# A change to a kernel

A Trainium2 kernel in raw Bass. Each change is traced through the code before it is run; then its result is given, and at the end why.

## The inputs

From the reference program:

~~~python
kernel_name = 'mk_vit_tower_d2_tok_img512_r4_03a5ab'
~~~

The reference program's inputs, by name, type and shape:

~~~text
x: float32 [64, 3, 224, 224]
L0_tok_W_main: float32 [64, 768]
L0_tok_b_main: float32 [64]
L0_tok_W_sx: float32 [16, 768]
L0_tok_b_sx: float32 [16]
L0_tok_W_sy: float32 [16, 768]
L0_tok_b_sy: float32 [16]
L0_tok_ln_g: float32 [128]
L0_tok_ln_b: float32 [128]
L0_attn_A: float32 [128]
L0_attn_B: float32 [128, 128]
L0_attn_C: float32 [128, 128]
L0_attn_D: float32 [128, 128]
L0_attn_Wg: float32 [128, 128]
L0_attn_bias_h: float32 [128]
L0_attn_bias_y: float32 [128]
L0_ffn_W: float32 [7, 160, 160]
L0_ffn_b: float32 [7, 160]
L1_attn_W_ih: float32 [256, 128]
L1_attn_W_hh: float32 [256, 256]
L1_attn_b_ih: float32 [256]
L1_attn_b_hh: float32 [256]
L1_attn_W_out: float32 [128, 256]
L1_attn_b_out: float32 [128]
L1_ffn_W1: float32 [8, 128, 256]
L1_ffn_b1: float32 [8, 256]
L1_ffn_W2: float32 [8, 256, 128]
L1_ffn_b2: float32 [8, 128]
L1_ffn_Wg: float32 [128, 8]
L1_ffn_bg: float32 [8]
~~~

## The kernel

This version passes the check below. Parts that the changes do not touch are left out, as marked.

~~~python
from contextlib import ExitStack
import concourse.bass as bass
import numpy as np
from concourse import mybir
F32 = mybir.dt.float32
BF16 = mybir.dt.bfloat16
U32 = mybir.dt.uint32
I32 = mybir.dt.int32
ALU = mybir.AluOpType
ACT = mybir.ActivationFunctionType
AX = mybir.AxisListType
P = 128
B, SIDE, PATCH = 64, 14, 16
ROW = B * SIDE
HALF = ROW // 2
TILES = ROW // P
KC = 3 * PATCH * PATCH // P
PADDED = B * (SIDE + 1)
GROUP = 4
NE = 8
TOKENS = SIDE * ROW
TS = 256
MT = TS // P
CAP = TOKENS + TS
NTILES = (TOKENS + NE * (TS - 1)) // TS
WIDE = 2 * P + 4
WEXP = 4 * P + 4
NBUF = 8
NFIN = 4
NOWHERE = 60000.0
EPS = 1e-5
HSCALE = float(P) ** -0.5
SPANS = ((0, 4), (4, TILES))
V_TOKB, V_A, V_BH, V_BY, V_BO, NVEC = range(6)
LOOP = (2, 8)
LINKS = 21
POOL_LINKS = 10
PLAN = [
    ["e", "xp1", "d"],
    ["gates0", "tok_stats", "o0"],
    ["open0", "gates1"],
    ["open1", "o1", "n1", "project0a"],
    ["scan", "h4", "project0b"],
    ["h4_add", "y0", "y1", "h3n"],
    ["h1_stats", "h2", "keep0"],
    ["h2_add", "h4_stats", "xp2", "keep1", "z1n", "project0c", "project1a"],
    ["h2_stats", "xp3", "z5n", "project1b"],
    ["project1c"],
    ["z5", "z3n"],
    ["logits"],
# ... lines 51 to 53 left out
JOBS = {"e": (("e", 0), ("e", 1), 1), "gates0": (("sigmoid", 0), ("inputs", 0), 1),
# ... lines 55 to 59 left out
PER_ROW = {"e": 2, "sigmoid": 2, "inputs": 2, "o": 2, "h4": 2, "y": 2, "h2": 2, "d": 2, "z5": 2,
           "logits": 1, "z3": 2, "prefix": 1, "project0": 1, "project1": 1}
GENERAL = 4
class Row:
    def __init__(self, base, off):
        self.base, self.off, self.par = base, off, off % 2
    def valid(self):
        return not isinstance(self.base, int) or 0 <= self.base + self.off < SIDE
    def shift(self, by):
        return Row(self.base, self.off + by)
    def first(self):
        return isinstance(self.base, int) and self.base + self.off == 0
    def early(self):
        return isinstance(self.base, int) and self.base + self.off < 2
    def index(self):
        return self.base + self.off
    def count(self, per_row, n):
        return self.base * per_row + (self.off * per_row + n)
    def pair_count(self, per_row):
        if isinstance(self.base, int):
            return per_row * ((self.base + self.off) // 2 + 1)
        return self.base * (per_row // 2) + per_row * (self.off // 2 + 1)
def bank_turns():
    turns = []
    for name in (name for group in PLAN for name in group if name in JOBS):
        *jobs, off = JOBS[name]
        turns += [(kind, number, off) for kind, number in jobs]
    return turns
def bank_of(kind, job):
    return [t[:2] for t in TURNS].index((kind, job)) % GENERAL
TURNS = bank_turns()
def steps_of(group):
    first = group // 2 * 2 * GROUP
    return range(first + group % 2, min(SIDE, first + 2 * GROUP), 2)
def build(nc, x, w_tok, w_attn, vectors, rows_gb, w_ih, w_hh, w_out, b_rnn, w_gate, b_gate,
          ident, first_ids, triangle, experts, places, out):
    with ExitStack() as ctx:
        def sb(name, shape, dt=F32):
            return ctx.enter_context(nc.sbuf_tensor(name, shape, dt))
        def psum(name):
            return ctx.enter_context(nc.psum_tensor(name, [P, 512], F32))
        def sem(name):
            return ctx.enter_context(nc.semaphore(name))
# ... lines 103 to 127 left out
        zeros = sb("zeros", [P, PADDED])
        xs = [sb(f"xs{i}", [P, KC, ROW]) for i in range(2)]
        yp = [sb(f"yp{i}", [P, 1 + PADDED]) for i in range(2)]
        sh = [sb(f"sh{i}", [P, PADDED]) for i in range(2)]
        tok = [sb(f"tok{i}", [P, ROW]) for i in range(2)]
        tokT = sb("tokT", [P, TILES, P])
        h1 = [sb(f"h1_{i}", [P, TILES, P]) for i in range(2)]
        z1 = sb("z1", [P, TILES, P])
        z1f = sb("z1f", [P, ROW])
# ... lines 137 to 149 left out
        os_ = sb("os", [P, ROW])
        zh = [sb(f"zh{i}", [P, TILES, WIDE]) for i in range(2)]
        z5f = sb("z5f", [P, ROW])
        lg = sb("lg", [P, TILES, NE])
        lmax = sb("lmax", [P, TILES])
        onehot = sb("onehot", [P, TILES, NE])
        onehotb = sb("onehotb", [P, TILES * NE], BF16)
        place = sb("place", [P, TILES, NE])
        placef = sb("placef", [P, TILES])
        placeu = [sb(f"placeu{i}", [P, TILES], U32) for i in range(2)]
        pad = sb("pad", [P, MT, WIDE])
        tilex = sb("tilex", [1, NTILES, NE])
        tab = {n: t[0:1, 0:NTILES * NE].rearrange("p (t e) -> p t e", e=NE)
               for n, t in (("a", gate), ("b", inp))}
        row8 = {n: sb("row8_" + n, [1, NE]) for n in ("count", "tiles", "ends", "starts", "one")}
        row8i = sb("row8i", [1, NE], I32)
        tilef = {n: sb("tilef_" + n, [1, NTILES]) for n in ("place", "expert", "any")}
        tileu = {n: sb("tileu_" + n, [1, NTILES], U32) for n in ("place", "expert")}
        freeu = sb("freeu", [1, NE], U32)
        flat = [xs[i][:].rearrange("p k n -> p (k n)") for i in range(2)]
        rows = [flat[0][:, i * MT * WIDE:(i + 1) * MT * WIDE].rearrange("p (m f) -> p m f", f=WIDE)
                for i in range(NBUF)]
        wexp = [flat[1][:, i * WEXP:(i + 1) * WEXP] for i in range(NBUF)]
        after = NBUF * MT * WIDE
        fin = [flat[0][:, after + i * TS:after + (i + 1) * TS].rearrange("p (m f) -> p m f", f=P)
               for i in range(NFIN)]
        after = NBUF * WEXP
        hid = [flat[1][:, after + i * 2 * TS:after + (i + 1) * 2 * TS].rearrange(
            "p (m f) -> p m f", m=2) for i in range(2)]
        zt = [z1f[:, i * TS:(i + 1) * TS] for i in range(2)]
        yt = [ys[:, i * TS:(i + 1) * TS] for i in range(2)]
        fid = [sb(f"fid{i}", [P, MT], U32) for i in range(NFIN)]
        stats = {k: sb("stats_" + k, [P, TILES, 6]) for k in ("tok", "h1", "h2", "h4")}
        mv = {k: sb("mv_" + k, [P, TILES, 2]) for k in ("tok", "h1", "h2", "h4")}
        veps = {k: sb("veps_" + k, [P, TILES]) for k in ("tok", "h1", "h2", "h4", "h3")}
        minus_mean = {k: sb("minus_mean_" + k, [P, TILES]) for k in ("tok", "h1", "h2", "h4")}
        scale = {k: sb("scale_" + k, [P, TILES]) for k in ("tok", "h1", "h2", "h4", "h3")}
        shift = {k: sb("shift_" + k, [P, TILES]) for k in ("tok", "h1", "h2", "h4", "h3")}
        rstd = {k: sb("rstd_" + k, [P, TILES]) for k in ("h2", "h3")}
        one7, eps7 = sb("one7", [P, TILES]), sb("eps7", [P, TILES])
        scratch = sb("scratch", [P, 1])
        carrier = sb("carrier", [P, 3])
        bank = [psum(f"bank{i}") for i in range(GENERAL)]
        pbank = [psum(f"pbank{i}") for i in range(2)]
        rbank = [psum(f"rbank{i}") for i in range(2)]
        wtok_in = sem("wtok_in")
        weights_in = sem("weights_in")
        zeroed = sem("zeroed")
        consts_done = sem("consts_done")
        x_in = [sem("x_in0"), sem("x_in1")]
        shifts_in = [sem("shifts_in0"), sem("shifts_in1")]
        did = {p: sem("did_" + p) for p in PER_ROW}
        left = {p: sem("left_" + p) for p in PER_ROW}
        tok_done = sem("tok_done")
        stepped = sem("stepped")
        part_done = [sem(f"part_done{i}") for i in range(3)]
        rest_done = sem("rest_done")
        kept = sem("kept")
        clipped, decayed = sem("clipped"), sem("decayed")
        split_done = sem("split_done")
        bparts_in = sem("bparts_in")
        xp_done = sem("xp_done")
        v = {n: sem("v_" + n) for n in ("logits", "place")}
        moments_done = {k: sem("moments_" + k) for k in ("tok", "h1", "h2", "h4")}
        scaled = {k: sem("scaled_" + k) for k in ("tok", "h1", "h2", "h4")}
        affine = sem("affine")
        n1_done, z1_done, z3_done, h3_done, z5_done = (
            sem(n + "_done") for n in ("n1", "z1", "z3", "h3", "z5"))
        scattered = [sem("scattered0"), sem("scattered1")]
        ends_known, tables_done, pads_in = sem("ends_known"), sem("tables_done"), sem("pads_in")
        tile_in = [sem(f"tile_in{i}") for i in range(NBUF)]
        t_z, t_zt, t_h, t_hid, t_hid1, t_y, t_yt, t_o, t_fin = (
            sem("t_" + n) for n in ("z", "zt", "h", "hid", "hid1", "y", "yt", "o", "fin"))
        out_done = [sem(f"out_done{i}") for i in range(NFIN)]
        scan_done = sem("scan_done")
        dve_chain, pool_chain = sem("dve_chain"), sem("pool_chain")
        t_ids = sem("t_ids")
        t_carried = sem("t_carried")
        scratched = sem("scratched")
        carried = sem("carried")
        def wv(i):
            return vec[:, i:i + 1]
        def slot(eng, s, piece, before_step):
            for j, group in enumerate(PLAN):
                if s.valid():
                    before_step(s, j)
                for name in group:
                    piece(s, name)
        def all_slots(eng, piece, step, before=lambda: None, steady=lambda: None):
            for n in range(-4, LOOP[0] + 1):
                slot(eng, Row(0, n), piece, step)
            before()
            with eng.Fori(LOOP[0], LOOP[1] - 1, 2) as base:
                for n in range(2):
                    slot(eng, Row(base, n + 1), piece, step)
                steady()
            for n in range(LOOP[1] + 1, SIDE + 1):
                slot(eng, Row(0, n), piece, step)
        def write_pads(eng, some):
            eng.wait_ge(ends_known, 1)
            for e in some:
                at = eng.value_load(freeu[0:1, e:e + 1], min_val=0, max_val=NE * CAP - TS)
                eng.dma_start(places[bass.ds(at, TS), :].rearrange("(p m) f -> p m f", m=MT),
                              pad[:]).then_inc(pads_in, 16)
        block = ctx.enter_context(nc.Block())
        @block.sync
        def _(sp):
            sp.dma_start(wtok[:], w_tok).then_inc(wtok_in, 16)
            sp.dma_start(xs[0][:], x[0]).then_inc(x_in[0], 16)
            for dst, src in [(wattn, w_attn), (vec, vectors), (gb, rows_gb), (wih, w_ih),
                             (whh, w_hh), (wout, w_out), (brow, b_rnn), (wgate, w_gate),
                             (bgate, b_gate), (eye, ident), (ids, first_ids), (tri32, triangle)]:
                sp.dma_start(dst[:], src).then_inc(weights_in, 16)
            sp.dma_start(xs[1][:], x[1]).then_inc(x_in[1], 16)
            sp.wait_ge(split_done, 1)
            for i in range(3):
                sp.dma_start(bparts[i:i + 1, :], bsplit[0:1, i, :]).then_inc(bparts_in, 16)
            sp.wait_ge(consts_done, 1)
            def piece(s, name):
                if name == "xp1":
                    nxt = s.shift(5)
                    if nxt.valid() and not nxt.early():
                        sp.wait_ge(did["project1"], nxt.count(1, -1))
                        sp.dma_start(xs[nxt.par][:], x[nxt.index()]).then_inc(x_in[nxt.par], 16)
                if name == "finish_tok":
                    f, nxt = s.shift(3), s.shift(4)
                    if f.valid():
                        dst, mine = sh[f.par], yp[f.par]
                        if nxt.valid():
                            sp.wait_ge(left["project1"], nxt.count(1, 1))
                        if f.first():
                            sp.dma_start(dst[112:128, :], zeros[0:16, :]).then_inc(shifts_in[0], 16)
                        s_in = shifts_in[f.par]
                        sp.dma_start(dst[64:80, 0:PADDED - 1], mine[80:96, 2:]).then_inc(s_in, 16)
                        sp.dma_start(dst[80:96, :], mine[64:80, 0:PADDED]).then_inc(s_in, 16)
                        below = yp[nxt.par][112:128, 1:] if nxt.valid() else zeros[0:16, :]
                        sp.dma_start(dst[96:112, :], below).then_inc(s_in, 16)
                        if nxt.valid():
                            if not f.first():
                                sp.wait_ge(tok_done, f.count(1, 0))
                            sp.dma_start(sh[nxt.par][112:128, :], mine[96:112, 1:])\
                                .then_inc(shifts_in[nxt.par], 16)
            all_slots(sp, piece, lambda s, j: None)
            write_pads(sp, range(0, NE, 2))
            sp.wait_ge(pads_in, 16 * NE)
            for i in range(2):
                sp.wait_ge(scattered[i], 16 * TILES * SIDE // 2)
            sp.wait_ge(tables_done, 1)
            def load(t, i, first):
                if not first:
                    sp.wait_ge(t_fin, t - NBUF + 1)
                at = sp.value_load(tileu["place"][0:1, bass.ds(t, 1)], min_val=0,
                                   max_val=NE * CAP - TS)
                sp.dma_start(rows[i][:], places[bass.ds(at, TS), :].rearrange(
                    "(p m) f -> p m f", m=MT)).then_inc(tile_in[i], 16)
                e = sp.value_load(tileu["expert"][0:1, bass.ds(t, 1)], min_val=0, max_val=NE - 1)
                sp.dma_start(wexp[i][:], experts[bass.ds(e, 1), :, :].rearrange(
                    "e p w -> (e p) w")).then_inc(tile_in[i], 16)
            for i in range(NBUF):
                load(i, i, True)
            with sp.Fori(NBUF, NTILES - NBUF + 1, NBUF) as t:
                for i in range(NBUF):
                    load(t + i, i, False)
        @block.tensor
        def _(pe):
            pe.wait_ge(wtok_in, 16)
            def claim(s, name, job):
                t = [turn[:2] for turn in TURNS].index((name, job))
                before = [(s, b) for b in range(t - GENERAL, -1, -GENERAL)]
                before += [(s.shift(-1), b) for b in reversed(range(len(TURNS)))
                           if b % GENERAL == t % GENERAL]
                for at, b in before:
                    p, j, off = TURNS[b]
                    if at.shift(off).valid():
                        pe.wait_ge(left[p], at.shift(off).count(PER_ROW[p], j + 1))
                        break
                return bank[t % GENERAL]
            def transposes(s, r, name, src):
                for c, (a, b) in enumerate(SPANS):
                    dst = claim(s, name, c)
                    for m in range(a, b):
                        ins = pe.transpose(dst[:, (m - a) * P:(m - a + 1) * P], src(m), eye[:])
                    ins.then_inc(did[name], 1)
            def piece(s, name):
                u, w, v_, d = s.shift(1), s.shift(-1), s.shift(4), s.shift(2)
                if name.startswith("project") and v_.valid():
                    c, part = int(name[7]), "abc".index(name[8])
                    if part == 0 and not v_.first():
                        pe.wait_ge(left[name[:8]], v_.count(1, 0))
                    if part == 0 and c == 0:
                        pe.wait_ge(x_in[v_.par], v_.pair_count(16))
                    for k in range(part * KC // 3, (part + 1) * KC // 3):
                        ins = pe.matmul(pbank[c][:, 0:HALF], wtok[:, k, :],
                                        xs[v_.par][:, k, c * HALF:(c + 1) * HALF],
                                        start=(k == 0), stop=(k == KC - 1))
                    if part == 2:
                        ins.then_inc(did[name[:8]], 1)
                if name == "d" and d.valid():
                    if d.first():
                        pe.wait_ge(weights_in, 16 * 12)
                        pe.wait_ge(consts_done, 1)
                        pe.wait_ge(bparts_in, 48)
                    pe.wait_ge(tok_done, d.count(1, 1))
                    transposes(s, d, "d", lambda m: tok[d.par][:, m * P:(m + 1) * P])
                if name.startswith("xp"):
                    inputs_of_group(s if name != "xp0" else u, int(name[2]))
                if name == "e" and u.valid():
                    pe.wait_ge(z1_done, u.count(1, 1))
                    transposes(s, u, "e", lambda m: z1[:, m, :])
                if name in ("gates0", "gates1") and u.valid():
                    c = int(name[5])
                    pe.wait_ge(left["e"], u.count(2, 2))
                    for i, kind in enumerate(("sigmoid", "inputs")):
                        dst = claim(s, kind, c)
                        pe.matmul(dst[:, 0:HALF], wattn[:, i, :],
                                  z1f[:, c * HALF:(c + 1) * HALF], start=True, stop=True)\
                            .then_inc(did[kind], 1)
                if name in ("y0", "y1") and u.valid():
                    c = int(name[1])
                    dst = claim(s, "y", c)
                    pe.matmul(dst[:, 0:HALF], wattn[:, 3, :], z1f[:, c * HALF:(c + 1) * HALF],
                              start=True, stop=False)
                    if c == 0:
                        pe.wait_ge(scan_done, u.count(1, 1))
                    pe.matmul(dst[:, 0:HALF], wattn[:, 2, :],
                              hs[u.par][:, c * HALF:(c + 1) * HALF],
                              start=False, stop=True).then_inc(did["y"], 1)
                if name == "h2" and u.valid():
                    pe.wait_ge(left["y"], u.count(2, 2))
                    transposes(s, u, "h2", lambda m: ys[:, m * P:(m + 1) * P])
                if name == "z3" and u.valid():
# ... lines 381 to 392 left out
                if name == "h4" and w.valid():
                    pe.wait_ge(left["o"], w.count(2, 2))
                    transposes(s, w, "h4", lambda m: os_[:, m * P:(m + 1) * P])
                if name == "z5" and w.valid():
                    pe.wait_ge(z5_done, w.count(1, 1))
                    transposes(s, w, "z5", lambda m: zh[w.par][:, m, 0:P])
                if name == "logits" and w.valid():
                    pe.wait_ge(left["z5"], w.count(2, 2))
                    dst = claim(s, name, 0)
                    for m in range(TILES):
# ... lines 403 to 420 left out
            def inputs_of_group(r, g):
# ... lines 422 to 425 left out
                if g == 0:
                    pe.wait_ge(left["z3"], r.count(2, 2))
                if not r.first() or g >= 2:
                    pe.wait_ge(kept, r.count(4, g - 1))
# ... lines 430 to 439 left out
            def step(s, j):
# ... lines 441 to 443 left out
                for part in range(3):
                    pe.wait_ge(part_done[part], s.count(SIDE, j))
                    for m in range(2):
                        for k in range(2):
# ... lines 448 to 455 left out
            def turn(t, i, z, mid, y):
# ... lines 457 to 473 left out
                if y:
                    k = (i + 1) % 2
                    pe.wait_ge(t_yt, t)
                    if y != "first":
                        pe.wait_ge(t_fin, t - 2)
                    for m in range(MT):
                        ins = pe.transpose(rbank[k][:, m * P:(m + 1) * P],
# ... lines 481 to 500 left out
        def _(act):
            act.wait_ge(weights_in, 16 * 12)
            act.wait_ge(zeroed, 1)
            def leave(r, name, job, dst, src, func=ACT.Identity, **kw):
                act.wait_ge(did[name], r.count(PER_ROW[name], job + 1))
                nc.scalar.activation(dst, src, func, **kw).then_inc(left[name], 1)
            def turn_bank(name, job):
                return bank[bank_of(name, job)]
            def leave_transposes(r, name, dst):
                for c, (a, b) in enumerate(SPANS):
                    leave(r, name, c, dst(a, b), turn_bank(name, c)[:, 0:(b - a) * P])
            def normalise(dst, src, key):
                for m in range(TILES):
                    ins = nc.scalar.activation(dst[:, m, 0:P], src[:, m, :], ACT.Identity,
                                               bias=shift[key][:, m:m + 1],
                                               scale=scale[key][:, m:m + 1])
                return ins
            def piece(s, name):
                u, w, v_, d = s.shift(1), s.shift(-1), s.shift(4), s.shift(2)
                if name.startswith("project") and name[8] == "c" and v_.valid():
                    c, name = int(name[7]), name[:8]
                    src = pbank[c]
                    act.wait_ge(did[name], v_.count(1, 1))
                    if c == 0 and not v_.early():
                        act.wait_ge(tok_done, v_.count(1, -1))
                        act.wait_ge(shifts_in[(v_.par + 1) % 2], v_.shift(-1).pair_count(64) - 48)
                        act.wait_ge(did["d"], v_.count(2, -2))
                    nc.scalar.activation(tok[v_.par][0:64, c * HALF:(c + 1) * HALF],
                                         src[0:64, 0:HALF], ACT.Identity, bias=vec[0:64, 0:1])
                    dst = yp[v_.par][64:128, 1:].rearrange("p (b j) -> p b j", j=SIDE + 1)[
                        :, c * B // 2:(c + 1) * B // 2, 0:SIDE]
                    nc.scalar.activation(dst, src[64:128, 0:HALF].rearrange(
                        "p (b j) -> p b j", j=SIDE), ACT.Identity).then_inc(left[name], 1)
                if name == "d" and d.valid():
                    leave_transposes(d, "d", lambda a, b: tokT[:, a:b, :])
# ... lines 536 to 561 left out
                if name == "n1" and d.valid():
                    act.wait_ge(scaled["tok"], d.count(1, 1))
                    normalise(h1[d.par], tokT, "tok").then_inc(n1_done, 1)
                if name == "z1n" and d.valid():
                    act.wait_ge(scaled["h1"], d.count(1, 1))
                    if not d.first():
                        act.wait_ge(did["e"], d.count(2, 0))
                    normalise(z1, h1[d.par], "h1").then_inc(z1_done, 1)
                if name == "z3n" and u.valid():
                    act.wait_ge(scaled["h2"], u.count(1, 1))
# ... lines 572 to 574 left out
                if name == "h3n" and s.valid():
                    if not s.early():
                        act.wait_ge(left["h4"], s.count(2, -2))
                    normalise(h3[s.par], h2, "h2").then_inc(h3_done, 1)
                if name == "z5n" and w.valid():
# ... lines 580 to 590 left out
                if name == "z5" and w.valid():
                    leave_transposes(w, "z5", lambda a, b: z5f[:, a * P:b * P])
            all_slots(act, piece, lambda s, j: None)
            write_pads(act, range(1, NE, 2))
            def tile_z(t, n, first):
                act.wait_ge(t_z, t + 1)
                if not first:
                    act.wait_ge(t_h, 2 * (t - 1))
                nc.scalar.activation(zt[n % 2][:], bank[n % 2][:, 0:TS], ACT.Identity)\
                    .then_inc(t_zt, 1)
            def tile_rest(t, i, first):
                act.wait_ge(t_h, 2 * t + 1)
                if not first:
                    act.wait_ge(t_y, t - 1)
                nc.scalar.activation(hid[i % 2][:, 0, :], pbank[0][:, 0:TS], ACT.Relu,
                                     bias=wexp[i][:, 4 * P:4 * P + 1]).then_inc(t_hid, 1)
                act.wait_ge(t_y, t + 1)
                if not first:
                    act.wait_ge(t_o, t - 1)
                nc.scalar.activation(yt[i % 2][:], bank[2 + i % 2][:, 0:TS], ACT.Identity,
                                     bias=wexp[i][:, 4 * P + 2:4 * P + 3]).then_inc(t_yt, 1)
            tile_z(0, 0, True)
            for t in range(NBUF):
                tile_z(t + 1, t + 1, t + 1 < 2)
                tile_rest(t, t, t < 2)
            with act.Fori(NBUF, NTILES - 2 * NBUF + 1, NBUF) as t:
                for i in range(NBUF):
                    tile_z(t + i + 1, i + 1, False)
                    tile_rest(t + i, i, False)
            for t in range(NTILES - NBUF, NTILES):
                if t + 1 < NTILES:
                    tile_z(t + 1, t + 1, False)
                tile_rest(t, t % NBUF, False)
        @block.gpsimd
        def _(pool):
            links = [0]
            def link(ins, s):
                links[0] += 1
                ins.then_inc(pool_chain, 1)
                if isinstance(s.base, int):
                    pool.wait_ge(pool_chain, links[0])
                else:
                    pool.wait_ge(pool_chain, (s.base - LOOP[0]) * POOL_LINKS + links[0])
            links_before = [0]
            def steady():
                turns = (LOOP[1] - LOOP[0]) // 2
                assert links[0] - links_before[0] == 2 * POOL_LINKS, links[0] - links_before[0]
                links[0] += (turns - 1) * 2 * POOL_LINKS
            pool.wait_ge(weights_in, 16 * 12)
            pool.wait_ge(consts_done, 1)
            def carry(cell=0, count=carried):
                nc.gpsimd.tensor_tensor(carrier[:, cell:cell + 1], carrier[:, 2:3],
                                        carrier[:, 2:3], ALU.add).then_inc(count, 1)
            def small(dst, a, b, op):
                return nc.gpsimd.tensor_tensor(dst[:], a[:], b[:], op)
            def scale_and_shift(s, r, key):
                pool.wait_ge(moments_done[key], r.count(1, 1))
                link(small(scale[key], veps[key], minus_half, ALU.pow), s)
                small(shift[key], minus_mean[key], scale[key], ALU.mult).then_inc(scaled[key], 1)
            def piece(s, name):
                u, w, d = s.shift(1), s.shift(-1), s.shift(2)
                if name == "tok_stats" and d.valid():
                    scale_and_shift(s, d, "tok")
                if name == "n1" and d.valid():
                    g = gb[:, 0, :].unsqueeze(1).broadcast_to([P, TILES, P])
                    b = gb[:, 1, :].unsqueeze(1).broadcast_to([P, TILES, P])
                    pool.wait_ge(n1_done, d.count(1, 1))
                    mine = h1[d.par][:]
                    nc.gpsimd.tensor_tensor(mine, mine, g, ALU.mult).then_inc(affine, 1)
                    pool.wait_ge(affine, d.count(2, 1))
                    nc.gpsimd.tensor_tensor(mine, mine, b, ALU.add).then_inc(affine, 1)
                if name == "h1_stats" and d.valid():
                    scale_and_shift(s, d, "h1")
                if name == "h2_stats" and u.valid():
                    pool.wait_ge(moments_done["h2"], u.count(1, 1))
                    link(small(rstd["h2"], veps["h2"], minus_half, ALU.pow), s)
                    link(small(scale["h2"], rstd["h2"], one7, ALU.add), s)
                    link(small(veps["h3"], scale["h2"], scale["h2"], ALU.mult), s)
                    link(nc.gpsimd.tensor_tensor(veps["h3"][:], veps["h3"][:], mv["h2"][:, :, 1],
                                                 ALU.mult), s)
                    link(small(veps["h3"], veps["h3"], eps7, ALU.add), s)
                    link(small(rstd["h3"], veps["h3"], minus_half, ALU.pow), s)
                    link(small(scale["h3"], scale["h2"], rstd["h3"], ALU.mult), s)
                    small(shift["h2"], minus_mean["h2"], rstd["h2"], ALU.mult)
                    small(shift["h3"], minus_mean["h2"], scale["h3"], ALU.mult)\
                        .then_inc(scaled["h2"], 1)
                if name == "h4_stats" and w.valid():
                    scale_and_shift(s, w, "h4")
                if name == "place" and w.valid():
                    pool.wait_ge(v["place"], w.count(1, 1))
                    carry()
                    for m in range(TILES):
                        nc.gpsimd.indirect_dma_start(
                            places, bass.IndirectOffsetOnAxis(ap=placeu[w.par][:, m:m + 1], axis=0),
                            zh[w.par][:, m, :], None, bounds_check=NE * CAP - 1,
                            oob_is_err=False).then_inc(scattered[w.par], 16)
            all_slots(pool, piece, lambda s, j: None,
                      lambda: links_before.append(links_before.pop() + links[0]), steady)
            def tile_out(t, i):
                pool.wait_ge(t_fin, t + 1)
                if not isinstance(t, int) or t:
                    pool.wait_ge(t_carried, t)
                carry(1, t_carried)
                for m in range(MT):
                    nc.gpsimd.indirect_dma_start(
                        out, bass.IndirectOffsetOnAxis(ap=fid[i % NFIN][:, m:m + 1], axis=0),
                        fin[i % NFIN][:, m, :], None, bounds_check=TOKENS - 1,
                        oob_is_err=False).then_inc(out_done[i % NFIN], 16)
            for t in range(NBUF):
                tile_out(t, t)
            with pool.Fori(NBUF, NTILES - NBUF + 1, NBUF) as t:
                for i in range(NBUF):
                    tile_out(t + i, i)
            for i in range(NFIN):
                pool.wait_ge(out_done[i], 16 * MT * NTILES // NFIN)
        @block.vector
        def _(dve):
            links = [0]
            def link(ins, s=Row(0, 0)):
                links[0] += 1
                ins.then_inc(dve_chain, 1)
                if isinstance(s.base, int):
                    dve.wait_ge(dve_chain, links[0])
                else:
                    dve.wait_ge(dve_chain, (s.base - LOOP[0]) * LINKS + links[0])
            link(dve.memset(zeros[:], 0.0))
            for i in range(2):
                link(dve.memset(yp[i][:], 0.0))
            dve.sem_inc(zeroed, 1)
            link(dve.memset(one7[:], 1.0))
            link(dve.memset(eps7[:], EPS))
            link(dve.memset(minus_half[:], -0.5))
            link(dve.memset(ones[:], 1.0))
            link(dve.memset(carrier[:], 0.0))
            link(dve.memset(ones3[:], 1.0))
            link(dve.memset(row8["one"][:], 1.0))
            link(dve.memset(pad[:], 0.0))
            link(dve.memset(pad[:, :, 2 * P:2 * P + 1], NOWHERE))
            for i in range(2):
                link(dve.memset(zh[i][:, :, 2 * P:WIDE], 0.0))
            for e in range(NE):
                link(dve.memset(rank[:, e:e + 1], float(NE - e)))
                link(dve.memset(region[:, e:e + 1], float(e * CAP)))
            for t in range(NTILES):
                ins = dve.memset(tilex[:, t, :], float(t))
            link(ins)
            link(dve.tensor_copy(free[:], region[:]))
            dve.wait_ge(weights_in, 16 * 12)
            link(dve.tensor_tensor(brow[:, 0, :], brow[:, 0, :], brow[:, 1, :], ALU.add))
            for i in range(3):
                link(dve.tensor_copy(bsplit[:, i, :], brow[:, 0, :]))
# ... lines 742 to 746 left out
            link(dve.tensor_copy(tri[:], tri32[:]))
            link(dve.tensor_scalar(byscaled[:], wv(V_BY), HSCALE, None, ALU.mult))
            link(dve.tensor_scalar(a_minus_1[:], wv(V_A), -1.0, None, ALU.add))
            dve.sem_inc(consts_done, 1)
            def turn_bank(name, job):
                return bank[bank_of(name, job)]
            links_before = [0]
            def steady():
                turns = (LOOP[1] - LOOP[0]) // 2
                assert links[0] - links_before[0] == 2 * LINKS, links[0] - links_before[0]
                links[0] += (turns - 1) * 2 * LINKS
            def moments(s, key, src):
                for m in range(TILES):
                    ins = dve.bn_stats(stats[key][:, m, :], src[:, m, :])
                link(ins, s)
                dve.memset(scratch[:], 0.0).then_inc(scratched, 1)
                for m in range(TILES):
                    ins = dve.bn_aggr(mv[key][:, m, :], stats[key][:, m, :])
                link(ins, s)
                dve.tensor_scalar(minus_mean[key][:], mv[key][:, :, 0], -1.0, None, ALU.mult)
                dve.tensor_scalar(veps[key][:], mv[key][:, :, 1], EPS, None, ALU.add)\
                    .then_inc(moments_done[key], 1)
            def piece(s, name):
                u, w, f, d = s.shift(1), s.shift(-1), s.shift(3), s.shift(2)
                if name == "finish_tok" and f.valid():
                    dve.wait_ge(shifts_in[f.par], f.pair_count(64))
                    dve.wait_ge(left["project1"], f.count(1, 1))
                    if not f.early():
                        dve.wait_ge(did["d"], f.count(2, -2))
                    own = yp[f.par][64:128, 1:].rearrange("p (b j) -> p b j", j=SIDE + 1)
                    other = sh[f.par][64:128, :].rearrange("p (b j) -> p b j", j=SIDE + 1)
                    dve.scalar_tensor_tensor(
                        tok[f.par][64:128, :].rearrange("p (b j) -> p b j", j=SIDE),
                        own[:, :, 0:SIDE], vec[64:128, 0:1], other[:, :, 0:SIDE],
                        ALU.add, ALU.add).then_inc(tok_done, 1)
                if name == "tok_stats" and d.valid():
                    dve.wait_ge(left["d"], d.count(2, 2))
                    moments(s, "tok", tokT)
                if name == "h1_stats" and d.valid():
                    dve.wait_ge(affine, d.count(2, 2))
                    moments(s, "h1", h1[d.par])
                if name in ("open0", "open1") and u.valid():
                    c = int(name[4])
                    cols = slice(c * HALF, (c + 1) * HALF)
                    dve.wait_ge(left["sigmoid"], u.count(2, c + 1))
                    dve.tensor_scalar(gate[:, cols], gate[:, cols], 0.05, 0.95, ALU.max, ALU.min)\
                        .then_inc(clipped, 1)
                    dve.wait_ge(clipped, u.count(2, c + 1))
                    dve.wait_ge(did["inputs"], u.count(2, c + 1))
                    dve.scalar_tensor_tensor(inp[:, cols], turn_bank("inputs", c)[:, 0:HALF],
                                             wv(V_BH), gate[:, cols], ALU.add, ALU.mult)\
                        .then_inc(left["inputs"], 1)
                if name == "scan" and u.valid():
                    dve.wait_ge(left["inputs"], u.count(2, 2))
                    dve.wait_ge(decayed, u.count(2, 2))
                    a3 = decay[:].rearrange("p (b j) -> p b j", j=SIDE)
# ... lines 803 to 814 left out
                if name == "h2_add" and u.valid():
                    if not u.first():
                        dve.wait_ge(h3_done, u.count(1, 0))
                    for c, (a, b) in enumerate(SPANS):
                        dve.wait_ge(did["h2"], u.count(2, c + 1))
                        dve.tensor_tensor(h2[:, a:b, :], h1[u.par][:, a:b, :],
                                          turn_bank("h2", c)[:, 0:(b - a) * P].rearrange(
                                              "p (m f) -> p m f", f=P), ALU.add)\
                            .then_inc(left["h2"], 1)
                if name == "h2_stats" and u.valid():
                    dve.wait_ge(left["h2"], u.count(2, 2))
                    moments(s, "h2", h2)
                if name == "h4_add" and w.valid():
                    mine = zh[w.par]
                    if not w.early():
                        dve.wait_ge(scattered[w.par], w.pair_count(16 * TILES) - 16 * TILES)
                    dve.wait_ge(h3_done, w.count(1, 1))
                    for c, (a, b) in enumerate(SPANS):
                        dve.wait_ge(did["h4"], w.count(2, c + 1))
                        dve.tensor_tensor(mine[:, a:b, P:2 * P], h3[w.par][:, a:b, :],
                                          turn_bank("h4", c)[:, 0:(b - a) * P].rearrange(
                                              "p (m f) -> p m f", f=P), ALU.add)\
                            .then_inc(left["h4"], 1)
                    link(dve.tensor_copy(mine[:, :, 2 * P], ids[:]), s)
                    link(dve.tensor_scalar(ids[:], ids[:], float(ROW), None, ALU.add), s)
                if name == "h4_stats" and w.valid():
                    dve.wait_ge(left["h4"], w.count(2, 2))
                    moments(s, "h4", zh[w.par][:, :, P:2 * P])
                if name == "pick" and w.valid():
# ... lines 844 to 846 left out
                    dve.tensor_tensor(lg[:], lg_in, bgate[:].unsqueeze(1).broadcast_to(
                        [P, TILES, NE]), ALU.add).then_inc(left["logits"], 1)
                    dve.wait_ge(left["logits"], w.count(1, 1))
                    link(dve.tensor_reduce(lmax[:], lg[:], AX.X, ALU.max), s)
                    link(dve.tensor_tensor(lg[:], lg[:], lmax[:].unsqueeze(2).broadcast_to(
# ... lines 852 to 862 left out
                if name == "place" and w.valid():
# ... lines 864 to 869 left out
                    dve.tensor_tensor(free[:], free[:], src[:, wide:wide + NE], ALU.add)\
                        .then_inc(left["prefix"], 1)
                    link(dve.tensor_tensor(place[:], place[:], onehot[:], ALU.mult), s)
                    link(dve.tensor_reduce(placef[:], place[:], AX.X, ALU.add), s)
                    if not w.early():
                        dve.wait_ge(scattered[w.par], w.pair_count(16 * TILES) - 16 * TILES)
                    dve.tensor_copy(placeu[w.par][:], placef[:]).then_inc(v["place"], 1)
                    dve.wait_ge(left["prefix"], w.count(1, 1))
            def step(s, j):
                if s.first() and j == 0:
# ... lines 880 to 900 left out
                "count", "tiles", "ends", "starts", "one"))
# ... lines 902 to 911 left out
            def over_tiles(a):
                return a.unsqueeze(1).broadcast_to(wide)
# ... lines 914 to 933 left out
            def tile_hidden(t, i, first):
                dve.wait_ge(t_h, 2 * t + 2)
                if not first:
                    dve.wait_ge(t_y, t - 1)
                dve.tensor_scalar(hid[i % 2][:, 1, :], pbank[1][:, 0:TS],
                                  wexp[i][:, 4 * P + 1:4 * P + 2], 0.0, ALU.add, ALU.max)\
                    .then_inc(t_hid1, 1)
            def tile_fin(t, i, first):
                n = i % NFIN
                if first:
                    dve.wait_ge(t_o, t + 1)
                else:
                    dve.wait_ge(out_done[n], first_use(t, n))
                    dve.wait_ge(t_o, t + 1)
                dve.tensor_copy(fid[n][:], rows[i][:, :, 2 * P]).then_inc(t_ids, 1)
                dve.wait_ge(t_ids, t + 1)
                dve.tensor_tensor(fin[n][:], rows[i][:, :, P:2 * P],
                                  rbank[i % 2][:, 0:TS].rearrange("p (m f) -> p m f", f=P),
                                  ALU.add).then_inc(t_fin, 1)
            def first_use(t, n):
                return (t - n) * (16 * MT // NFIN)
# ... lines 955 to 963 left out
def patch_rows(x):
    t = np.asarray(x).reshape(B, 3, SIDE, PATCH, SIDE, PATCH).transpose(2, 1, 3, 5, 0, 4)
    return np.ascontiguousarray(t.reshape(SIDE, KC, P, ROW).transpose(0, 2, 1, 3))
def patch_weights(w_main, w_sx, w_sy):
    d, ds, h = w_main.shape[0], w_sx.shape[0], PATCH // 2
    w = np.zeros((d + 4 * ds, 3, PATCH, PATCH), w_main.dtype)
    w[:d] = w_main.reshape(d, 3, PATCH, PATCH)
    sx, sy = (a.reshape(ds, 3, PATCH, PATCH) for a in (w_sx, w_sy))
    w[d:d + ds, :, :, h:] = sx[:, :, :, :h]
    w[d + ds:d + 2 * ds, :, :, :h] = sx[:, :, :, h:]
    w[d + 2 * ds:d + 3 * ds, :, h:, :] = sy[:, :, :h, :]
    w[d + 3 * ds:, :, :h, :] = sy[:, :, h:, :]
    return np.ascontiguousarray(w.reshape(-1, KC, P).transpose(2, 1, 0))
def kernel(**inputs):
# ... lines 978 to 1009 left out
    args = [nc.dram_tensor(f"in_{k}", t.shape, mybir.dt.from_np(t.dtype),
                           kind="ExternalInput").ap() for k, t in arrays.items()]
    places = nc.dram_tensor("places", (NE * CAP, WIDE), F32, kind="Internal").ap()
    out = nc.dram_tensor("out", (TOKENS, P), F32, kind="ExternalOutput").ap()
# ... lines 1014 to 1019 left out
~~~

## The check

Each version is built for the chip and then run in the instruction-level simulator with its race detector on. The run must end, and the outputs must be finite and agree with the reference within bounds. A version can fail by a data race, a semaphore race, a deadlock, NaN or inf, wrong values, a read of memory that it has not written, or a refusal by the build. The simulator fills memory that was never written with NaN and refuses most reads of bytes that still belong to an earlier tile.

## Change 1, to the kernel above

~~~diff
--- before.py
+++ after.py
@@ -26,7 +26,7 @@
 WIDE = 2 * P + 4
 WEXP = 4 * P + 4
 NBUF = 8
-NFIN = 4
+NFIN = 8
 NOWHERE = 60000.0
 EPS = 1e-5
 HSCALE = float(P) ** -0.5
@@ -170,8 +170,7 @@
         rows = [flat[0][:, i * MT * WIDE:(i + 1) * MT * WIDE].rearrange("p (m f) -> p m f", f=WIDE)
                 for i in range(NBUF)]
         wexp = [flat[1][:, i * WEXP:(i + 1) * WEXP] for i in range(NBUF)]
-        after = NBUF * MT * WIDE
-        fin = [flat[0][:, after + i * TS:after + (i + 1) * TS].rearrange("p (m f) -> p m f", f=P)
+        fin = [(h1[0], h1[1], tokT)[i // 3][:, i % 3 * MT:(i % 3 + 1) * MT, :]
                for i in range(NFIN)]
         after = NBUF * WEXP
         hid = [flat[1][:, after + i * 2 * TS:after + (i + 1) * 2 * TS].rearrange(
@@ -196,7 +195,7 @@
         weights_in = sem("weights_in")
         zeroed = sem("zeroed")
         consts_done = sem("consts_done")
-        x_in = [sem("x_in0"), sem("x_in1")]
+        x_in = [[sem(f"x_in{i}_{c}") for c in range(2)] for i in range(2)]
         shifts_in = [sem("shifts_in0"), sem("shifts_in1")]
         did = {p: sem("did_" + p) for p in PER_ROW}
         left = {p: sem("left_" + p) for p in PER_ROW}
@@ -254,13 +253,18 @@
         block = ctx.enter_context(nc.Block())
         @block.sync
         def _(sp):
+            def load_patches(par, row):
+                for c in range(2):
+                    cols = slice(c * HALF, (c + 1) * HALF)
+                    sp.dma_start(xs[par][:, :, cols], x[row][:, :, cols])\
+                        .then_inc(x_in[par][c], 16)
             sp.dma_start(wtok[:], w_tok).then_inc(wtok_in, 16)
-            sp.dma_start(xs[0][:], x[0]).then_inc(x_in[0], 16)
+            load_patches(0, 0)
             for dst, src in [(wattn, w_attn), (vec, vectors), (gb, rows_gb), (wih, w_ih),
                              (whh, w_hh), (wout, w_out), (brow, b_rnn), (wgate, w_gate),
                              (bgate, b_gate), (eye, ident), (ids, first_ids), (tri32, triangle)]:
                 sp.dma_start(dst[:], src).then_inc(weights_in, 16)
-            sp.dma_start(xs[1][:], x[1]).then_inc(x_in[1], 16)
+            load_patches(1, 1)
             sp.wait_ge(split_done, 1)
             for i in range(3):
                 sp.dma_start(bparts[i:i + 1, :], bsplit[0:1, i, :]).then_inc(bparts_in, 16)
@@ -270,18 +274,19 @@
                     nxt = s.shift(5)
                     if nxt.valid() and not nxt.early():
                         sp.wait_ge(did["project1"], nxt.count(1, -1))
-                        sp.dma_start(xs[nxt.par][:], x[nxt.index()]).then_inc(x_in[nxt.par], 16)
+                        load_patches(nxt.par, nxt.index())
                 if name == "finish_tok":
                     f, nxt = s.shift(3), s.shift(4)
                     if f.valid():
                         dst, mine = sh[f.par], yp[f.par]
-                        if nxt.valid():
-                            sp.wait_ge(left["project1"], nxt.count(1, 1))
+                        sp.wait_ge(left["project1"], f.count(1, 1))
                         if f.first():
                             sp.dma_start(dst[112:128, :], zeros[0:16, :]).then_inc(shifts_in[0], 16)
                         s_in = shifts_in[f.par]
                         sp.dma_start(dst[64:80, 0:PADDED - 1], mine[80:96, 2:]).then_inc(s_in, 16)
                         sp.dma_start(dst[80:96, :], mine[64:80, 0:PADDED]).then_inc(s_in, 16)
+                        if nxt.valid():
+                            sp.wait_ge(left["project1"], nxt.count(1, 1))
                         below = yp[nxt.par][112:128, 1:] if nxt.valid() else zeros[0:16, :]
                         sp.dma_start(dst[96:112, :], below).then_inc(s_in, 16)
                         if nxt.valid():
@@ -336,8 +341,8 @@
                     c, part = int(name[7]), "abc".index(name[8])
                     if part == 0 and not v_.first():
                         pe.wait_ge(left[name[:8]], v_.count(1, 0))
-                    if part == 0 and c == 0:
-                        pe.wait_ge(x_in[v_.par], v_.pair_count(16))
+                    if part == 0:
+                        pe.wait_ge(x_in[v_.par][c], v_.pair_count(16))
                     for k in range(part * KC // 3, (part + 1) * KC // 3):
                         ins = pe.matmul(pbank[c][:, 0:HALF], wtok[:, k, :],
                                         xs[v_.par][:, k, c * HALF:(c + 1) * HALF],
@@ -638,9 +643,9 @@
                 links[0] += (turns - 1) * 2 * POOL_LINKS
             pool.wait_ge(weights_in, 16 * 12)
             pool.wait_ge(consts_done, 1)
-            def carry(cell=0, count=carried):
+            def carry(cell=0, count=carried, by=1):
                 nc.gpsimd.tensor_tensor(carrier[:, cell:cell + 1], carrier[:, 2:3],
-                                        carrier[:, 2:3], ALU.add).then_inc(count, 1)
+                                        carrier[:, 2:3], ALU.add).then_inc(count, by)
             def small(dst, a, b, op):
                 return nc.gpsimd.tensor_tensor(dst[:], a[:], b[:], op)
             def scale_and_shift(s, r, key):
@@ -686,21 +691,22 @@
                             oob_is_err=False).then_inc(scattered[w.par], 16)
             all_slots(pool, piece, lambda s, j: None,
                       lambda: links_before.append(links_before.pop() + links[0]), steady)
-            def tile_out(t, i):
-                pool.wait_ge(t_fin, t + 1)
+            def tiles_out(t, i):
+                pool.wait_ge(t_fin, t + 2)
                 if not isinstance(t, int) or t:
                     pool.wait_ge(t_carried, t)
-                carry(1, t_carried)
-                for m in range(MT):
-                    nc.gpsimd.indirect_dma_start(
-                        out, bass.IndirectOffsetOnAxis(ap=fid[i % NFIN][:, m:m + 1], axis=0),
-                        fin[i % NFIN][:, m, :], None, bounds_check=TOKENS - 1,
-                        oob_is_err=False).then_inc(out_done[i % NFIN], 16)
-            for t in range(NBUF):
-                tile_out(t, t)
-            with pool.Fori(NBUF, NTILES - NBUF + 1, NBUF) as t:
-                for i in range(NBUF):
-                    tile_out(t + i, i)
+                carry(1, t_carried, 2)
+                for n in (i, i + 1):
+                    for m in range(MT):
+                        nc.gpsimd.indirect_dma_start(
+                            out, bass.IndirectOffsetOnAxis(ap=fid[n][:, m:m + 1], axis=0),
+                            fin[n][:, m, :], None, bounds_check=TOKENS - 1,
+                            oob_is_err=False).then_inc(out_done[n], 16)
+            for i in range(0, NFIN, 2):
+                tiles_out(i, i)
+            with pool.Fori(NFIN, NTILES - NFIN + 1, NFIN) as t:
+                for i in range(0, NFIN, 2):
+                    tiles_out(t + i, i)
             for i in range(NFIN):
                 pool.wait_ge(out_done[i], 16 * MT * NTILES // NFIN)
         @block.vector
~~~

### Trace

**Step 1. Hunks, in order.**
- `NFIN` 4 → 8: number of `fin`, `fid` and `out_done` slots.
- `fin` moves from the tail of `flat[0]` into `h1[0]`, `h1[1]` and `tokT`.
- `x_in` becomes `[parity][half]`, adding two semaphores.
- `load_patches` issues two half-row DMAs in place of one, at three call sites.
- SP `finish_tok`: the opening wait becomes `left["project1"] >= f.count(1, 1)`. The wait for `nxt` moves below the first two shift DMAs.
- PE projections wait on `x_in[par][c]` for both halves.
- `carry` gains `by`.
- `tile_out` becomes `tiles_out`, two tiles per wait, with `t_carried` rising by 2.

**Step 2. New `fin` slices: in bounds and disjoint?** `TILES = 896 // 128 = 7`, `MT = 2`. i=0,1,2 give `h1[0]` 0:2, 2:4, 4:6. i=3,4,5 give the same in `h1[1]`. i=6,7 give `tokT` 0:2, 2:4. Each is [128, 2, 128], the shape DVE adds into and `fin[n][:, m, :]` reads. All stay below 7.

Are the old contents still in use? Row 13's `tokT` is read by ACT for `n1` and by DVE for moments. `h1` is read by ACT `z1n` and DVE `h2_add`. DVE writes `fin[0]` only after `t_o`, which descends from tile loads that SP issues after `scattered` reaches its total. Those scatters descend from `h4`, and so from all of these reads.

**Step 3. Output slots.** `NTILES = (12544 + 2040) // 256 = 56`. `first_use(t, n) = (t - n) * (32 // 8)`: t=8, n=0 gives 32, the two 16-increments of tile 0; t=48 gives 192 = 6·32. Pool's final wait is 16·2·56//8 = 224 = 7·32. The calls passing `first` to `tile_fin` are left out.

Pool trips: the static part does 0, 2, 4, 6; the loop starts at 8, ..., 48 and reaches pair 54. Waits on `t_fin` are 2, 4, ..., 56. `t_carried` is 2 after the first pair, and the second waits for 2; at t=54 it waits for 54, and 27 carries of 2 give 54. Can waiting for pairs deadlock? DVE at tile 8 needs tile 0 out, which needs `t_fin >= 2`. SP's load of tile 8 needs `t_fin >= 1`. No cycle. The Trainium skill's overview gives compute semaphores steps of 1; whether an increment of 2 is refused is not settled by printed lines, so no fault rests on it.

**Step 4. Patch loads.** `x` is (14, P, KC, 896) after `patch_rows`; `[:, :, cols]` takes 448 columns, matching `xs`. Row 0 brings `x_in[0][0]` and `x_in[0][1]` to 16; PE waits `pair_count(16)` = 16 at part "a" of each half. Row 7 as Row(2, 5): 2·8 + 16·3 = 64, four odd rows.

Overwrite: row r waits `did["project1"] >= r - 1`, so row r-2 has been consumed in both halves. PE had waited for both of its loads, so each semaphore has one DMA in flight. This holds for rows 2, 7 and 13.

**Step 5. SP `finish_tok`, data being read.** `dst[64:80]` and `dst[80:96]` read `mine = yp[f.par]`, rows 64 to 96. ACT wrote these for row f, and `left["project1"] >= f + 1` follows the second half; ACT is strict FIFO. The DMA of `below` reads row f+1 and keeps its wait for f+2. These reads are covered.

**Step 6. Overwriting `sh[f.par]`.** The reader is DVE `finish_tok` of f-2. ACT's project of row f waits `tok_done >= f.count(1, -1) = f - 1`, so rows 0..f-2 are finished before `left["project1"]` reaches f+1. The earlier wait still orders this overwrite.

**Step 7. What else relied on the removed early wait?** ACT, before overwriting `yp[v_.par]`, has:
`act.wait_ge(shifts_in[(v_.par + 1) % 2], v_.shift(-1).pair_count(64) - 48)`.
It guards the read of row v-2's `mine[96:112, 1:]` by the DMA into `sh[nxt.par][112:128]`, issued at f = v-2 and counted on row v-1's parity. Each row puts four DMAs, 64, on its semaphore; subtracting 48 waits for the first alone.

Before the change, the other three DMAs of f = v-1 came after `left["project1"] >= v + 1`. ACT raises that only after this very wait. Only the 112:128 DMA could meet it.

**Step 8. The same by hand, v=2.** ACT waits `shifts_in[1] >= 64 - 48 = 16`.
- SP, f=0: after `left["project1"] >= 2` it issues `sh[1][112:128] <- yp[0][96:112]`, +16 on `shifts_in[1]`.
- SP, f=1 (next slot): `left["project1"] >= 2` is already met. `dst[64:80]` and `dst[80:96]`, both into `sh[1]`, go out at once, each +16 on `shifts_in[1]`.
- Only then comes the wait for `left["project1"] >= 3`, which is row 2.

Does something between these hold SP until ACT has passed? At `xp1` of that slot, nxt = 3 and SP waits `did["project1"] >= 2`, which PE gives for row 1. That does not need ACT's row 2. So three DMAs can be in flight on `shifts_in[1]` while ACT waits for 16.

**Step 9. Does DMA order rescue it?** All are on SP's queue, but the Trainium skill's DMA page says completion is not FIFO per issuing engine, and that with several DMAs sharing a semaphore a partial count does not say which bytes landed. Increments from `dst[64:80]` and `dst[80:96]` can meet the 16.

Do ACT's other waits cover the read? `tok_done >= 1` says DVE finished row 0, which needed `shifts_in[0]`, not `shifts_in[1]`. `did["d"]` at 0 concerns `tok`. None covers it. ACT may then write `yp[0][64:128]` while the first DMA still reads `yp[0][96:112]`.

**Step 10. A middle and a late row.** v=7: the wait is on `shifts_in[0]` for row 6, 256 - 48 = 208 = 3·64 + 16. Row 6's two early DMAs need only `left["project1"] >= 7`, met by row 6. v=13: row 12's parity, 448 - 48 = 400, with the same three candidates. The pattern repeats for every row from 2.

DVE's own wait is for the full `pair_count(64)` and is unambiguous, since the next same-parity DMA waits on `tok_done`.

**Step 11. Weighing.** Slots, patch loads and output pairs hold. The moved wait leaves ACT's partial-count wait open to three different DMA increments, first at row 2 and independent of data. The same hole also permits an overwrite race on `yp`, but it shows first as a wait that different increments can meet. The forecast is a semaphore race on `shifts_in`. The remaining doubt is whether the detector treats same-queue DMAs as ordered.

Verdict before the run: it fails with a semaphore race (chance of passing: 14 in 100).

### Result

The version failed with a semaphore race.

~~~text
SemaphoreRace: Activation (I-6615) waits for semaphore $109 shifts_in1 >= 16, which can be met by SP (I-83) (incremented it to 16) and also by SP (I-89) (incremented it to 48): on hardware the wait may pass after either.
~~~

## Trying a fix

Step 8 found this: Activation I-6615 is row 2's `shifts_in1 >= 16`; SP I-83 brings the count to 16 and I-89 to 48. The carried-row DMA needs its own semaphore per parity; restoring the early wait would undo the earlier issue of two shifts.

~~~diff
--- before.py
+++ after.py
@@ -198,4 +198,5 @@
         x_in = [[sem(f"x_in{i}_{c}") for c in range(2)] for i in range(2)]
         shifts_in = [sem("shifts_in0"), sem("shifts_in1")]
+        edge_in = [sem("edge_in0"), sem("edge_in1")]
         did = {p: sem("did_" + p) for p in PER_ROW}
         left = {p: sem("left_" + p) for p in PER_ROW}
@@ -282,5 +283,5 @@
                         sp.wait_ge(left["project1"], f.count(1, 1))
                         if f.first():
-                            sp.dma_start(dst[112:128, :], zeros[0:16, :]).then_inc(shifts_in[0], 16)
+                            sp.dma_start(dst[112:128, :], zeros[0:16, :]).then_inc(edge_in[0], 16)
                         s_in = shifts_in[f.par]
                         sp.dma_start(dst[64:80, 0:PADDED - 1], mine[80:96, 2:]).then_inc(s_in, 16)
@@ -294,5 +295,5 @@
                                 sp.wait_ge(tok_done, f.count(1, 0))
                             sp.dma_start(sh[nxt.par][112:128, :], mine[96:112, 1:])\
-                                .then_inc(shifts_in[nxt.par], 16)
+                                .then_inc(edge_in[nxt.par], 16)
             all_slots(sp, piece, lambda s, j: None)
             write_pads(sp, range(0, NE, 2))
@@ -529,5 +530,5 @@
                     if c == 0 and not v_.early():
                         act.wait_ge(tok_done, v_.count(1, -1))
-                        act.wait_ge(shifts_in[(v_.par + 1) % 2], v_.shift(-1).pair_count(64) - 48)
+                        act.wait_ge(edge_in[(v_.par + 1) % 2], v_.shift(-1).pair_count(16))
                         act.wait_ge(did["d"], v_.count(2, -2))
                     nc.scalar.activation(tok[v_.par][0:64, c * HALF:(c + 1) * HALF],
@@ -776,5 +777,6 @@
                 u, w, f, d = s.shift(1), s.shift(-1), s.shift(3), s.shift(2)
                 if name == "finish_tok" and f.valid():
-                    dve.wait_ge(shifts_in[f.par], f.pair_count(64))
+                    dve.wait_ge(shifts_in[f.par], f.pair_count(48))
+                    dve.wait_ge(edge_in[f.par], f.pair_count(16))
                     dve.wait_ge(left["project1"], f.count(1, 1))
                     if not f.early():
~~~

Each row now adds one 16 to `edge_in` and 48 to `shifts_in`. ACT's wait counts only carried-row DMAs, and the next one of that parity follows `tok_done`, which DVE raises after both full counts. Row 6 gives 64 and 192, matching four even rows. Two more semaphores are needed, and the output pairs keep their increment of 2. Those are the remaining risks, and both look small. Chance of passing: 85 in 100.

The patched version passed the check.

The patched version passed and was not run on a chip. The patch cures the fault: ACT's wait now counts only the DMAs into `[112:128, :]` of one `sh` buffer, and the last that it counts is the one whose read it guards. For `edge_in[0]` the first of them is the copy of `zeros` for row 0, which carries no row. DVE still waits for all four DMAs of a row. No overlap of the change is given up; the two shift DMAs still go out early. The cost is two semaphores and a second DVE wait. The output pairs and half-row loads ran together with the rest.

## Why change 1 failed

The deciding rule is in the Trainium skill's DMA page: completion is not FIFO per issuing engine, and DMAs in flight on one semaphore can fill each other's count. Before the change, the `nxt` wait stood in front of the two shift DMAs, and so kept their increments behind ACT's wait. A chip could be harmed: ACT may write `yp[0]` while a DMA still reads it (not run).

The trace in hindsight. Steps 7 and 8 decide the case and hold. Step 9 reaches the right finding with one false value: it says "`did["d"]` at 0", but for v = 2, `v_.count(2, -2)` is 2·2 - 2 = 2, both transposes of row 0. That wait still does not cover the read of `yp[0]`, so the finding stands.

The doubt in step 11 is settled for this wait: the checker does not take the increments of these same-queue DMAs on one semaphore as ordered. The doubt in step 3 is settled for builder and simulator, since the patched version keeps `carry(1, t_carried, 2)`. The `yp` overwrite race named in step 11 did not show in the patched version, where ACT waits for the guarded DMA itself. The calls with `first` to `tile_fin` were left out and decided nothing.

To carry over. When a wait is moved below DMA issues, list the semaphores those DMAs raise and look for waits elsewhere on a partial count of them. Such a wait is sound if each increment that it does not count is ordered after the wait, or after the increments that it counts; otherwise order them so, or give the awaited DMA its own semaphore.
